# Splitting the clearing semaphore between the two phases so that the first input loads of the second phase start earlier

A Trainium2 kernel in raw Bass, reviewed for correctness before it was run.

## The reference

~~~python
import numpy as np
import jax
import jax.numpy as jnp
def _softmax(x, axis=-1):
    return jax.nn.softmax(x, axis=axis)
def _gelu(x):
    return jax.nn.gelu(x, approximate=True)
def _silu(x):
    return jax.nn.silu(x)
def _sigmoid(x):
    return jax.nn.sigmoid(x)
def _layernorm(x, axis=-1, eps=1e-05):
    m = jnp.mean(x, axis=axis, keepdims=True)
    v = jnp.var(x, axis=axis, keepdims=True)
    return (x - m) / jnp.sqrt(v + eps)
def _scatter_add(tgt, idx, src, axis=0):
    return tgt.at[idx].add(src)
def _segment_sum(src, seg, n):
    return jax.ops.segment_sum(src, seg, n)
kernel_name = 'mk_sandwich_d1_jaxref_r4_e6cff5'
def setup_inputs(seed: int=0):
    np.random.seed(seed)
    _w = jnp.asarray
    def _L0_attn_setup():
        import math
        import jax, jax.numpy as jnp
        import numpy as np
        A = 256
        H = 16
        HS = A // H
        M = 64
        ITERS = 6
        def split_heads(t):
            B, L, _ = t.shape
            return t.reshape(B, L, H, HS).transpose(0, 2, 1, 3)
        def moore_penrose_pinv(x, num_iter):
            abs_x = jnp.abs(x)
            col = abs_x.sum(axis=-1).max(axis=-1)
            row = abs_x.sum(axis=-2).max(axis=-1)
            z = jnp.swapaxes(x, -1, -2) / (col * row)[..., None, None]
            I = jnp.eye(x.shape[-1], dtype=x.dtype)
            for _ in range(num_iter):
                xz = x @ z
                z = 0.25 * z @ (13.0 * I - xz @ (15.0 * I - xz @ (7.0 * I - xz)))
            return z
        key = jax.random.key(seed)
        ks = jax.random.split(key, 6)
        x = jax.random.normal(ks[0], (4, 1024, A), dtype=jnp.float32)
        s = 1.0 / math.sqrt(A)
        Wk = jax.random.normal(ks[1], (A, A), dtype=jnp.float32) * s
        Wq = jax.random.normal(ks[2], (A, A), dtype=jnp.float32) * s
        Wv = jax.random.normal(ks[3], (A, A), dtype=jnp.float32) * s
        Wo = jax.random.normal(ks[4], (A, A), dtype=jnp.float32) * s
        bo = jnp.zeros((A,), dtype=jnp.float32)
        return {'x': x, 'Wk': Wk, 'Wq': Wq, 'Wv': Wv, 'Wo': Wo, 'bo': bo}
    _L0_attn_in = _L0_attn_setup()
    def _L0_ffn_setup():
        import jax, jax.numpy as jnp
        import numpy as np
        DIM = 256
        def _reference_tuple_inner(x, W_r, W_k, W_v, mu_r, mu_k):
            B, T, C = x.shape
            x_prev = jnp.concatenate([jnp.zeros((B, 1, C), x.dtype), x[:, :-1, :]], axis=1)
            xr = mu_r * x + (1.0 - mu_r) * x_prev
            xk = mu_k * x + (1.0 - mu_k) * x_prev
            r = jax.nn.sigmoid(jnp.einsum('btc,dc->btd', xr, W_r))
            k = jnp.einsum('btc,dc->btd', xk, W_k)
            k_act = jnp.square(jax.nn.relu(k))
            out = r * jnp.einsum('btc,dc->btd', k_act, W_v)
            new_state = x[:, -1, :]
            return (out, new_state)
        key = jax.random.key(seed)
        ks = jax.random.split(key, 6)
        B, T, C = (8, 512, DIM)
        x = jax.random.normal(ks[0], (B, T, C), dtype=jnp.float32)
        s = 1.0 / np.sqrt(C)
        W_r = jax.random.uniform(ks[1], (C, C), jnp.float32, -s, s)
        W_k = jax.random.uniform(ks[2], (C, C), jnp.float32, -s, s)
        W_v = jax.random.uniform(ks[3], (C, C), jnp.float32, -s, s)
        mu_r = jax.random.uniform(ks[4], (C,), jnp.float32)
        mu_k = jax.random.uniform(ks[5], (C,), jnp.float32)
        return {'x': x, 'W_r': W_r, 'W_k': W_k, 'W_v': W_v, 'mu_r': mu_r, 'mu_k': mu_k}
    _L0_ffn_in = _L0_ffn_setup()
    _d = {'L0_attn_x': _L0_attn_in['x'], 'L0_attn_Wk': _L0_attn_in['Wk'], 'L0_attn_Wq': _L0_attn_in['Wq'], 'L0_attn_Wv': _L0_attn_in['Wv'], 'L0_attn_Wo': _L0_attn_in['Wo'], 'L0_attn_bo': _L0_attn_in['bo'], 'L0_ffn_W_r': _L0_ffn_in['W_r'], 'L0_ffn_W_k': _L0_ffn_in['W_k'], 'L0_ffn_W_v': _L0_ffn_in['W_v'], 'L0_ffn_mu_r': _L0_ffn_in['mu_r'], 'L0_ffn_mu_k': _L0_ffn_in['mu_k']}
    _x0 = _d['L0_attn_x']
    _d['L0_attn_x'] = jax.random.normal(jax.random.fold_in(jax.random.key(seed), 1), (8, 2048, 256), dtype=_x0.dtype)
    del _x0
    return _d
def reference(L0_attn_x, L0_attn_Wk, L0_attn_Wq, L0_attn_Wv, L0_attn_Wo, L0_attn_bo, L0_ffn_W_r, L0_ffn_W_k, L0_ffn_W_v, L0_ffn_mu_r, L0_ffn_mu_k):
    def _L0_attn_ref(x, Wk, Wq, Wv, Wo, bo):
        import math
        import jax, jax.numpy as jnp
        import numpy as np
        A = 256
        H = 16
        HS = A // H
        M = 64
        ITERS = 6
        def split_heads(t):
            B, L, _ = t.shape
            return t.reshape(B, L, H, HS).transpose(0, 2, 1, 3)
        def moore_penrose_pinv(x, num_iter):
            abs_x = jnp.abs(x)
            col = abs_x.sum(axis=-1).max(axis=-1)
            row = abs_x.sum(axis=-2).max(axis=-1)
            z = jnp.swapaxes(x, -1, -2) / (col * row)[..., None, None]
            I = jnp.eye(x.shape[-1], dtype=x.dtype)
            for _ in range(num_iter):
                xz = x @ z
                z = 0.25 * z @ (13.0 * I - xz @ (15.0 * I - xz @ (7.0 * I - xz)))
            return z
        B, L, _ = x.shape
        k = split_heads(x @ Wk)
        q = split_heads(x @ Wq)
        v = split_heads(x @ Wv)
        q = q / math.sqrt(HS)
        denom = L // M
        q_l = q.reshape(B, H, M, denom, HS).sum(axis=-2) / denom
        k_l = k.reshape(B, H, M, denom, HS).sum(axis=-2) / denom
        s1 = jax.nn.softmax(jnp.einsum('bhld,bhmd->bhlm', q, k_l), axis=-1)
        s2 = jax.nn.softmax(jnp.einsum('bhmd,bhnd->bhmn', q_l, k_l), axis=-1)
        s3 = jax.nn.softmax(jnp.einsum('bhmd,bhld->bhml', q_l, k), axis=-1)
        z_star = moore_penrose_pinv(s2, ITERS)
        out = s1 @ (z_star @ (s3 @ v))
        out = out.transpose(0, 2, 1, 3).reshape(B, L, A)
        return out @ Wo + bo
    def _L0_ffn_ref(x, W_r, W_k, W_v, mu_r, mu_k):
        import jax, jax.numpy as jnp
        import numpy as np
        DIM = 256
        def _reference_tuple_inner(x, W_r, W_k, W_v, mu_r, mu_k):
            B, T, C = x.shape
            x_prev = jnp.concatenate([jnp.zeros((B, 1, C), x.dtype), x[:, :-1, :]], axis=1)
            xr = mu_r * x + (1.0 - mu_r) * x_prev
            xk = mu_k * x + (1.0 - mu_k) * x_prev
            r = jax.nn.sigmoid(jnp.einsum('btc,dc->btd', xr, W_r))
            k = jnp.einsum('btc,dc->btd', xk, W_k)
            k_act = jnp.square(jax.nn.relu(k))
            out = r * jnp.einsum('btc,dc->btd', k_act, W_v)
            new_state = x[:, -1, :]
            return (out, new_state)
        return _reference_tuple_inner(x, W_r, W_k, W_v, mu_r, mu_k)[0]
    x = L0_attn_x
    x = x + _layernorm(_L0_attn_ref(_layernorm(x, axis=-1), L0_attn_Wk, L0_attn_Wq, L0_attn_Wv, L0_attn_Wo, L0_attn_bo), axis=-1)
    x = x + _layernorm(_L0_ffn_ref(_layernorm(x, axis=-1), L0_ffn_W_r, L0_ffn_W_k, L0_ffn_W_v, L0_ffn_mu_r, L0_ffn_mu_k), axis=-1)
    return x
_drawn_inputs = setup_inputs
def setup_inputs(seed=0):
    import zlib
    import numpy as np
    out = dict(_drawn_inputs(seed))
    spreads = {'L0_attn_bo': (0.0, 0.1)}
    factors = {}
    for name, (base, spread) in spreads.items():
        noise = np.random.default_rng([zlib.crc32(name.encode()), seed]).standard_normal(out[name].shape)
        drawn = base * np.exp(spread * noise) if base else spread * noise
        out[name] = jnp.asarray(drawn.astype(out[name].dtype))
    for name, factor in factors.items():
        out[name] = (out[name] * factor).astype(out[name].dtype)
    return out
~~~

## The kernel before

This version passed the check below.

Parts that the change does not touch are left out, as marked.

~~~python
from contextlib import ExitStack
import concourse.bass as bass
from concourse import mybir
F32 = mybir.dt.float32
F16 = mybir.dt.float16
ALU = mybir.AluOpType
ACT = mybir.ActivationFunctionType
AX = mybir.AxisListType
P = 128
HALF = P // 2
def sandwich(nc, x, Wk, Wq, Wv, Wo, bo, W_r, W_k, W_v, mu_r, mu_k, out):
    B, L, A = x.shape
    H, HS, M, ITERS = 16, 16, 64, 6
    KB = A // P
    HB = H // KB
    PAIRS, PB = H // 2, H // 2 // KB
    CH = 512
    NC, NT = L // CH, CH // P
    DEN = L // M
    TM = P // DEN
    EPS = 1e-5
    QSCALE = HS ** -0.5
    assert HS * HB == P and M == HALF and NC == 4 and NT == 4
    ctx = ExitStack()
    with ctx:
        def sb(name, shape, dt=F32, c=ctx):
            return c.enter_context(nc.sbuf_tensor(name, shape, dt))
        def sem(name):
            return ctx.enter_context(nc.semaphore(name))
        bank = [ctx.enter_context(nc.psum_tensor(f"bank{i}", [P, 512], F32)) for i in range(2)]
        wide = [ctx.enter_context(nc.psum_tensor(f"wide{i}", [P, 1024], F32)) for i in range(2)]
        acc = [ctx.enter_context(nc.psum_tensor(f"acc{i}", [P, 512], F32)) for i in range(2)]
        lm_dram = nc.dram_tensor("landmarks", [B, P, 4 * KB * M], F16).ap()
        zt_dram = nc.dram_tensor("inverse", [B, P, PAIRS * M], F32).ap()
# ... lines 35 to 45 left out
        WS = 16.0
# ... lines 47 to 60 left out
        NCONST = 15
        NW = 7 + 1 + 2
        part1 = ctx.enter_context(ExitStack())
        GR = 4
        ROWS = range(GR)
        NTL = NC * NT
# ... lines 67 to 84 left out
        X = [sb(f"X{s}", [P, PAIRS, M], c=part1) for s in ROWS]
        XT = [sb(f"XT{s}", [P, PAIRS, M], c=part1) for s in ROWS]
# ... lines 87 to 94 left out
        XS, ZS, SS = 64.0, 16.0, 16.0
# ... lines 96 to 120 left out
        STATS = ([("st", 0), ("st", 1)] + [k for s in range(2, GR) for k in (("pw", s - 2), ("st", s))]
# ... lines 122 to 177 left out
        class Norm:
# ... lines 179 to 189 left out
            def stats(self, dve, src, g, c):
# ... lines 191 to 194 left out
                dve.wait_ge(self.stats_made, g + 1)
                if not (isinstance(g, int) and g < self.copies):
                    dve.wait_ge(self.applied, g + 1 - self.copies)
                hold(dve)
# ... lines 199 to 203 left out
                act.wait_ge(self.mv_made, g + 1)
                nc.scalar.activation(self.ln[:, :], self.mv[c % self.copies][:, :, 1], ACT.Ln,
                                     bias=EPS).then_inc(self.ln_made, 1)
                act.wait_ge(self.ln_made, g + 1)
                nc.scalar.activation(self.rstd[c % self.copies][:, :], self.ln[:, :], ACT.Exp,
                                     scale=-0.5).then_inc(self.rstd_made, 1)
            def apply(self, dve, dst, src, g, c):
                dve.wait_ge(self.rstd_made, g + 1)
                k = c % self.copies
                for t in range(NT):
                    ins = nc.vector.tensor_scalar(dst[:, t, :], src[:, t, :], self.mv[k][:, t, 0:1],
                                                  self.rstd[k][:, t:t + 1], ALU.subtract, ALU.mult)
                ins.then_inc(self.applied, 1)
        norm_x = Norm("norm_x", 2)
        norm_y = Norm("norm_y")
        norm_m = Norm("norm_m")
        norm_f = Norm("norm_f")
        setup2 = sem("setup2")
        x_in = [sem(f"x_in{i}") for i in range(2)]
        xhat_read = sem("xhat_read")
        bank_full = [sem(f"bank{i}_full") for i in range(2)]
        bank_drained = [sem(f"bank{i}_drained") for i in range(2)]
        wide_full = [sem(f"wide{i}_full") for i in range(2)]
        wide_drained = [sem(f"wide{i}_drained") for i in range(2)]
        acc_full = [sem(f"acc{i}_full") for i in range(2)]
        acc_drained = [sem(f"acc{i}_drained") for i in range(2)]
        x_hi = sem("x_hi")
        q_hi = sem("q_hi")
        k_hi = sem("k_hi")
        m3_max = sem("m3_max")
        q_bd_in = sem("q_bd_in")
        kA_bd_in = sem("kA_bd_in")
        kE_bd_in = sem("kE_bd_in")
        k_stack_in = sem("k_stack_in")
        q_stack_in = sem("q_stack_in")
        NKS = 3 * 4
        zt_in = sem("zt_in")
# ... lines 241 to 257 left out
        NEXT = ("X", "XA", "R", "A", "B1", "B2", "C1", "C2", "M", "F")
        PRO = [("X", 0), ("X", 1), ("XA", 0), ("R", 0), ("XA", 1), ("A", 0), ("X", 2), ("B1", 0), ("R", 1),
# ... lines 260 to 263 left out
        BODY = [("W", 0), ("D", 0), ("E", 0), ("V", 0), ("X", 0), ("H", 0), ("D", 1), ("O", 0), ("XA", 0),
# ... lines 265 to 274 left out
        LAST = [k for k in BODY if k[0] not in NEXT]
        USES = {"X": (0, 0, 0), "R": (1, 0, 0), "A": (2, 0, 1), "B1": (0, 1, 0), "B2": (0, 1, 0),
# ... lines 277 to 297 left out
        def part2_program(eng, stage):
# ... lines 299 to 302 left out
            with eng.Fori(0, B - 1) as b:
                base = [p + b * n for p, n in zip(pro_n, body_n)]
                at, _ = uses(BODY, base)
                for key in BODY:
                    if key[0] in stage:
                        stage[key[0]](at, b + 1 if key[0] in NEXT else b, key[1])
            base = [p + (B - 1) * n for p, n in zip(pro_n, body_n)]
            at, _ = uses(LAST, base)
# ... lines 311 to 314 left out
        def _(sp):
# ... lines 316 to 320 left out
            for w, src in enumerate([mu_r, mu_k]):
                sp.dma_start(mu[:, w, :], src.rearrange("(k p) -> p k", p=P),
                             allow_slow_non_contiguous=True).then_inc(weights_in, 16)
            with sp.Fori(0, B // GR) as i:
                for s in ROWS:
                    n = i * GR + s
                    sp.wait_ge(p_pooled, i * GR + max(s + 1 - NX1, 0))
                    hold(sp)
                    sp.dma_start(x1in[s % NX1][:, :, :], x[bass.ds(n, 1)].rearrange("a (t p) n -> p (a t) n", p=P))\
                        .then_inc(p_in[s], 16)
                for s in ROWS:
                    n = i * GR + s
                    sp.wait_ge(p_dve, of(dve_steps, i, "lmlo", s))
                    hold(sp)
                    sp.dma_start(lm_dram[bass.ds(n, 1)].rearrange("a p n -> p (a n)"),
                                 lm16[s][:, :, :, :].rearrange("p a k m -> p (a k m)")).then_inc(lm_out, 16)
            sp.wait_ge(lm_out, 16 * B)
            sp.wait_ge(zt_out, 16 * B)
            sp.wait_ge(p_pe, len(pe_steps) * B // GR)
            sp.wait_ge(setup2, 8)
            def load_q(b):
                load_bd(q_bd, False, 0, b, q_bd_in)
                src = lm_dram[bass.ds(b, 1)].rearrange("a p (t w k m) -> p (a t) w k m", t=2, w=2, k=KB)
                for slot, t in enumerate((0, 1, 0)):
                    for h in range(HB):
                        q, j = h // 2, h % 2
                        r = slice(32 * slot + HS * j, 32 * slot + HS * (j + 1))
                        sp.dma_start(q_stack[r, q::PB, j * M:(j + 1) * M],
                                     src[h * HS:(h + 1) * HS, t, 0, :, :]).then_inc(q_stack_in, 16)
            def load_bd(dst, lo, key, b, done):
                n = 2 if lo else 1
                src = lm_dram[bass.ds(b, 1)].rearrange("a p (t w k m) -> p (a t) w k m", t=2, w=2, k=KB)
                for h in range(HB):
                    r = slice(h * HS, (h + 1) * HS)
                    for t in range(n):
                        sp.dma_start(dst[r, t, :, h, :], src[r, t, key, :, :]).then_inc(done, 16)
            def load_x(b, c):
                if not (isinstance(b, int) and c < 2):
                    sp.wait_ge(norm_x.applied, b * NC + c - 1)
                    hold(sp)
                src = x[bass.ds(b, 1), c * CH:(c + 1) * CH, :].rearrange("a (t p) n -> p (a t) n", p=P)
                sp.dma_start(xin[c % 2][:, :, :], src).then_inc(x_in[c % 2], 16)
            def stage_X(at, b, c):
                if c == 0:
                    if not isinstance(b, int):
                        sp.wait_ge(m3_max, b)
                        hold(sp)
                    load_bd(kA_bd, False, 1, b, kA_bd_in)
                    if isinstance(b, int):
                        load_q(b)
                if isinstance(b, int):
                    load_x(b, c)
            def stage_XA(at, b, c):
                if not isinstance(b, int) and c < 2:
                    load_x(b, c + 2)
            def stage_B1(at, b, c):
                for k in range(KB):
                    sp.wait_ge(acc_drained[k], at["A", c].acc + 1)
                hold(sp)
                for slot, src in enumerate((kh, kh, kl)):
                    for q in range(PB):
                        sp.dma_start(k_stack[32 * slot:32 * slot + 32, q::PB, c * CH:(c + 1) * CH],
                                     src[32 * q:32 * q + 32, :, :]).then_inc(k_stack_in, 16)
            def stage_F(at, b, c):
                if c:
                    return
                if not isinstance(b, int):
                    sp.wait_ge(k_bd_free, b)
                    sp.wait_ge(zt_free, b)
                    hold(sp)
                load_bd(kE_bd, True, 1, b, kE_bd_in)
                sp.dma_start(zt[:, :, :].rearrange("p a m -> p (a m)"),
                             zt_dram[bass.ds(b, 1)].rearrange("a p n -> p (a n)")).then_inc(zt_in, 16)
            def stage_W(at, b, c):
                if not isinstance(b, int):
                    load_x(b + 1, 0)
                    load_x(b + 1, 1)
                    sp.wait_ge(q_bd_free, b + 1)
                    hold(sp)
                    load_q(b + 1)
            def stage_E(at, b, c):
                sp.wait_ge(xm_made, b * NC + c)
                hold(sp)
                src = x[bass.ds(b, 1), c * CH:(c + 1) * CH, :].rearrange("a (t p) n -> p (a t) n", p=P)
                sp.dma_start(xres[:, :, :], src).then_inc(res_in[c % 2], 16)
            def stage_GA(at, b, c):
                sp.wait_ge(fin_made, b * NC + c + 1)
                hold(sp)
                dst = out[bass.ds(b, 1), c * CH:(c + 1) * CH, :].rearrange("a (t p) n -> p (a t) n", p=P)
# ... lines 410 to 415 left out
        def _(pool):
# ... lines 417 to 422 left out
            g.memset(neg_sel[:, :, :], 0.0).then_inc(const_made, 1)
            pool.wait_ge(const_made, 6)
            g.affine_select(out=ident[:, :], in_=ident[:, :], compare_op=ALU.not_equal, fill=1.0, base=0,
                            pattern=[[-1, P]], channel_multiplier=1).then_inc(const_made, 1)
            o = M - TM
            g.affine_select(out=pool_w[:, :], in_=pool_w[:, :], compare_op=ALU.is_ge, fill=0.0, base=DEN * o,
                            pattern=[[-DEN, 2 * M - TM]], channel_multiplier=1).then_inc(const_made, 1)
            pool.wait_ge(const_made, 8)
            g.affine_select(out=pool_w[:, :], in_=pool_w[:, :], compare_op=ALU.is_ge, fill=0.0,
                            base=DEN - 1 - DEN * o, pattern=[[DEN, 2 * M - TM]],
                            channel_multiplier=-1).then_inc(const_made, 1)
            g.affine_select(out=head_mask[:, :], in_=head_mask[:, :], compare_op=ALU.is_ge, fill=0.0, base=0,
                            pattern=[[-HS, HB]], channel_multiplier=1).then_inc(const_made, 1)
            pool.wait_ge(const_made, 10)
            g.affine_select(out=head_mask[:, :], in_=head_mask[:, :], compare_op=ALU.is_ge, fill=0.0,
                            base=HS - 1, pattern=[[HS, HB]], channel_multiplier=-1).then_inc(const_made, 1)
            op = ones_pair[:, :].rearrange("p (h d) -> p h d", h=2)
            g.affine_select(out=op, in_=op, compare_op=ALU.is_ge, fill=0.0, base=0,
                            pattern=[[-M, 2], [0, HS]], channel_multiplier=1).then_inc(const_made, 1)
            pool.wait_ge(const_made, 12)
            g.affine_select(out=op, in_=op, compare_op=ALU.is_ge, fill=0.0, base=M - 1,
                            pattern=[[M, 2], [0, HS]], channel_multiplier=-1).then_inc(const_made, 1)
            ns = neg_sel[:, :, :].rearrange("k p (j m) -> k p j m", j=2)
            g.affine_select(out=ns, in_=ns, compare_op=ALU.not_equal, fill=-1.0, base=0,
                            pattern=[[-2, PAIRS], [-1, 2], [0, M]], channel_multiplier=1).then_inc(const_made, 1)
            pool.wait_ge(const_made, 7)
            g.tensor_tensor(eye[:, :], ident[:, 0:M], ident[:, M:P], ALU.add).then_inc(const_made, 1)
            for s in ROWS:
                for t in (XT_bd, ST_bd, ZT_bd):
                    g.memset(t[s][:, :, :, :], 0.0).then_inc(p_zero, 1)
            pool.wait_ge(p_pe, len(pe_steps) * B // GR)
            pool.wait_ge(p_dve, len(dve_steps) * B // GR)
            pool.wait_ge(lm_out, 16 * B)
            pool.wait_ge(zt_out, 16 * B)
            g.memset(q_bd[:, :, :, :, :], 0.0).then_inc(setup2, 1)
            g.memset(kA_bd[:, :, :, :, :], 0.0).then_inc(setup2, 1)
            g.memset(kE_bd[:, :, :, :, :], 0.0).then_inc(setup2, 1)
            g.memset(wbd[:, :, :, :], 0.0).then_inc(setup2, 1)
            g.memset(q_stack[:, :, :], 0.0).then_inc(setup2, 1)
            pool.wait_ge(setup2, 5)
            g.memset(k_stack[3 * 32:P, :, :], 0.0).then_inc(setup2, 1)
            pool.wait_ge(setup2, 6)
            g.memset(k_stack[3 * 32:3 * 32 + 1, :, :], 1.0).then_inc(setup2, 1)
            pool.wait_ge(setup2, 7)
            g.memset(m1T[:, :], 0.0).then_inc(setup2, 1)
            def stage_OA(at, b, c):
                n = b * NC + c
                pool.wait_ge(res_in[c % 2], 16 * (b * 2 + c // 2 + 1))
                pool.wait_ge(norm_y.applied, n + 1)
                pool.wait_ge(fin_made, b * NC + max(c - 2, 0))
                g.tensor_tensor(xm[c % 3][:, :, :], yy[:, :, :], xres[:, :, :],
                                ALU.add).then_inc(xm_made, 1)
            def stage_T(at, b, c):
                u, n = at["T", c].bank, b * NC + c
                pool.wait_ge(xk_made, n)
                pool.wait_ge(carry, n + 1)
                for k in range(KB):
                    pool.wait_ge(bank_drained[k], u + 1)
                g.tensor_tensor(xkT[:, :, :], x2T[:, :, 1:CH + 1], x2T[:, :, 0:CH],
                                ALU.subtract).then_inc(dx_made, 1)
            def stage_GA(at, b, c):
                pool.wait_ge(norm_f.applied, b * NC + c + 1)
                g.tensor_tensor(ob[c % 2][:, :, :], ob[c % 2][:, :, :], xm[c % 3][:, :, :],
                                ALU.add).then_inc(fin_made, 1)
            part2_program(pool, {"OA": stage_OA, "T": stage_T, "GA": stage_GA})
        @block.scalar
        def _(act):
# ... lines 490 to 496 left out
            for w, src in enumerate((wq, wk, wv)):
                sc.activation(w16[:, w, 0, :, :], src[:, :, :], ACT.Copy, scale=WS).then_inc(w16_hi, 1)
            with act.Fori(0, B // GR) as i:
                for s in ROWS:
                    act.wait_ge(p_dve, of(dve_steps, i, "mv", s))
                    sc.activation(ln1[s][:, :], mv1[s][:, :, 1], ACT.Ln, bias=EPS).then_inc(p_act, 1)
                    act.wait_ge(p_act, of(act_steps, i, "ln", s))
                    sc.activation(rstd1[s][:, :], ln1[s][:, :], ACT.Exp, scale=-0.5).then_inc(p_act, 1)
                for s in ROWS:
                    act.wait_ge(p_pe, of(pe_steps, i, "lT", s))
                    sc.activation(xlT[s][:, :, :], pb[s][1][:, 0:KB * M].rearrange("p (k m) -> p k m", k=KB),
                                  ACT.Copy).then_inc(p_act, 1)
                for s in ROWS:
                    act.wait_ge(p_pe, of(pe_steps, i, "qk", s))
                    qk = pb[s][0][:, 0:2 * KB * M].rearrange("p (a k m) -> p a k m", a=2, k=KB)
                    sc.activation(qlT[s][:, 0, :, :], qk[:, 0, :, :], ACT.Copy, scale=QSCALE).then_inc(p_act, 1)
                    sc.activation(qlT[s][:, 1, :, :], qk[:, 1, :, :], ACT.Copy).then_inc(p_act, 1)
                    act.wait_ge(p_act, of(act_steps, i, "kl", s))
                    act.wait_ge(lm_out, 16 * GR * i)
                    sc.activation(lm16[s][:, 0:2, :, :], qlT[s][:, :, :, :], ACT.Copy).then_inc(p_act, 1)
                for s in ROWS:
                    act.wait_ge(p_dve, of(dve_steps, i, "shift", s))
                    sc.activation(X[s][:, :, :], X[s][:, :, :], ACT.Exp).then_inc(p_act, 1)
                for s in ROWS:
                    act.wait_ge(p_pe, of(pe_steps, i, "XT", s))
                    sc.activation(XT[s][:, :, :], pm(pb[s][0]), ACT.Copy).then_inc(p_act, 1)
                    act.wait_ge(p_act, of(act_steps, i, "XT", s))
                    sc.activation(ST_d[s][:, :, 0, :], XT[s][:, :, :], ACT.Copy, scale=XS).then_inc(p_act, 1)
                for s in ROWS:
                    act.wait_ge(p_dve, of(dve_steps, i, "gXT", s))
                    sc.activation(Z_d[s][:, :, 0, :], XT[s][:, :, :], ACT.Copy, scale=ZS).then_inc(p_act, 1)
                    sc.activation(ZT_d[s][:, :, 0, :], X[s][:, :, :], ACT.Copy, scale=ZS).then_inc(p_act, 1)
                def high(name, it, s, dst, src, scale):
                    act.wait_ge(p_pe, of(pe_steps, i, name, it, s))
                    sc.activation(dst[s][:, :, 0, :], pm(src), ACT.Copy, scale=scale).then_inc(p_act, 1)
                for it in range(ITERS):
                    for s in ROWS:
                        high("S", it, s, ST_d, pb[s][0], SS / (XS * ZS))
                    if it < ITERS - 1:
                        for s in ROWS:
                            if it == 0:
                                act.wait_ge(p_dve, of(dve_steps, i, "ZTlo", s))
                            else:
                                act.wait_ge(p_dve, of(dve_steps, i, "ZTlo", it - 1, s))
                            act.wait_ge(p_zero, 3 * GR)
                            for j in range(2):
                                r = slice(j * HALF, (j + 1) * HALF)
                                ins = sc.activation(ZT_bd[s][r, :, :, j * M:(j + 1) * M], ZT_d[s][r, :, :, :], ACT.Copy)
                            ins.then_inc(p_act, 1)
                    for s in ROWS:
                        high("T2", it, s, ST_d, pb[s][1], -1.0 / SS)
# ... lines 548 to 553 left out
                for s in ROWS:
                    n = i * GR + s
                    act.wait_ge(p_dve, of(dve_steps, i, "ZTlo", ITERS - 1, s))
                    hold(act)
                    act.dma_start(zt_dram[bass.ds(n, 1)].rearrange("a p n -> p (a n)"),
                                  X[s][:, :, :].rearrange("p a m -> p (a m)")).then_inc(zt_out, 16)
            act.wait_ge(p_pe, len(pe_steps) * B // GR)
            act.wait_ge(p_dve, len(dve_steps) * B // GR)
            act.wait_ge(lm_out, 16 * B)
            act.wait_ge(zt_out, 16 * B)
            def stage_X(at, b, c):
                if not (isinstance(b, int) and c < 2):
                    act.wait_ge(norm_x.applied, b * NC + c - 1)
                norm_x.root(act, b * NC + c, c)
# ... lines 568 to 587 left out
            def stage_F(at, b, c):
                u = at["F", 0].wide
                for t in range(c * NT, (c + 1) * NT):
                    act.wait_ge(wide_full[t % 2], u + t // 2 + 1)
                    if t >= 2:
                        act.wait_ge(e3_read, b * (NC * NT - 1) + t - 1)
                    sc.activation(e3[t % 2][:, :], wide[t % 2][:, :], ACT.Exp).then_inc(wide_drained[t % 2], 1)
            def stage_W(at, b, c):
                a = at["W", 0].acc
                act.wait_ge(acc_full[0], a + 1)
                sc.activation(uT[:, :], acc[0][:, 0:KB * P], ACT.Copy).then_inc(acc_drained[0], 1)
                act.wait_ge(acc_full[1], a + 1)
                sc.activation(rs3[:, :], acc[1][:, 0:256], ACT.Copy).then_inc(acc_drained[1], 1)
            def stage_V(at, b, c):
                u = at["V", 0].bank
                for j in range(2):
                    r = slice(j * HALF, (j + 1) * HALF)
                    act.wait_ge(bank_full[j], u + 1)
                    act.wait_ge(setup2, 8)
                    sc.activation(wbd[r, :, j, :], bank[j][r, 0:PAIRS * HS].rearrange("p (a d) -> p a d", a=PAIRS),
                                  ACT.Copy).then_inc(bank_drained[j], 1)
            def stage_D(at, b, c):
                u = at["D", c]
                for j in range(2):
                    act.wait_ge(bank_full[j], u.bank + 1)
                    sc.activation(m1T[0:H, j * 256:(j + 1) * 256], bank[j][0:H, 0:256],
                                  ACT.Copy).then_inc(bank_drained[j], 1)
            def stage_E(at, b, c):
                u = at["E", c]
                for j in range(PAIRS // 2):
                    act.wait_ge(wide_full[j % 2], u.wide + j // 2 + 1)
                    sc.activation(p1[:, 2 * j:2 * j + 2, :], wide[j % 2][:, :].rearrange("p (a n) -> p a n", a=2),
                                  ACT.Exp).then_inc(wide_drained[j % 2], 1)
            def stage_H(at, b, c):
                u, n = at["H", c].bank, b * NC + c
                for k in range(KB):
                    act.wait_ge(bank_full[k], u + 1)
# ... lines 625 to 668 left out
        def _(dve):
# ... lines 670 to 683 left out
            with dve.Fori(0, B // GR) as i:
                def done(*k):
                    dve.wait_ge(p_dve, of(dve_steps, i, *k))
                for name, s in STATS:
                    if name == "pw":
                        dve.wait_ge(p_act, of(act_steps, i, "rstd", s))
                        if s >= 2:
                            dve.wait_ge(p_pooled, i * GR + s - 1)
                        v.tensor_tensor(pw[s % 2][:, :].rearrange("p (t c) -> p t c", t=NTL)[:, :, 0:TM],
                                        pool_w[:, M - TM:M].unsqueeze(1).to_broadcast([P, NTL, TM]),
# ... lines 694 to 705 left out
                for s in ROWS:
                    dve.wait_ge(p_pooled, i * GR + s + 1)
                    v.bn_stats(stl[s][:, :], pb[s][0][0:M, 0:A]).then_inc(p_dve, 1)
                    done("stl", s)
# ... lines 710 to 714 left out
                for s in ROWS:
                    dve.wait_ge(p_act, of(act_steps, i, "lm", s))
                    v.tensor_tensor(lm16[s][:, 2:4, :, :], qlT[s][:, :, :, :], lm16[s][:, 0:2, :, :],
                                    ALU.subtract).then_inc(p_dve, 1)
# ... lines 719 to 725 left out
                for s in ROWS:
                    dve.wait_ge(p_pe, of(pe_steps, i, "logits", s))
                    dve.wait_ge(zt_out, 16 * GR * i)
                    v.tensor_reduce(mx[s][:, :], pm(pb[s][1]), AX.X, ALU.max).then_inc(p_dve, 1)
                    done("max", s)
                    v.tensor_tensor(X[s][:, :, :], pm(pb[s][1]), mx[s][:, :].unsqueeze(2).to_broadcast(full),
                                    ALU.subtract).then_inc(p_dve, 1)
                for s in ROWS:
                    dve.wait_ge(p_act, of(act_steps, i, "exp", s))
                    v.tensor_reduce(rsum1[s][:, :], X[s][:, :, :], AX.X, ALU.add).then_inc(p_dve, 1)
                    done("sum", s)
# ... lines 737 to 742 left out
                def low(hi_key, dst, src, scale):
                    dve.wait_ge(p_act, of(act_steps, i, *hi_key))
                    v.scalar_tensor_tensor(out=dst[:, :, 1, :], in0=src, scalar=scale, in1=dst[:, :, 0, :],
                                           op0=ALU.mult, op1=ALU.subtract).then_inc(p_dve, 1)
                def blocks(lo_key, dst, src):
                    dve.wait_ge(p_zero, 3 * GR)
                    done(*lo_key)
                    for j in range(2):
# ... lines 751 to 753 left out
                for s in ROWS:
                    dve.wait_ge(p_act, of(act_steps, i, "XT", s))
                    v.tensor_reduce(rc1[s][:, 1, :], XT[s][:, :, :], AX.X, ALU.add).then_inc(p_dve, 1)
                    low(("XThi", s), ST_d[s], XT[s][:, :, :], XS)
# ... lines 758 to 779 left out
                for it in range(ITERS):
# ... lines 781 to 788 left out
                    for s in ROWS:
                        if it < ITERS - 1:
                            low(("Z", it, s), Z_d[s], pm(pb[s][1]), 0.25 / SS)
                            low(("ZT", it, s), ZT_d[s], pm(pb[s][0]), 0.25 / SS)
                        else:
                            dve.wait_ge(p_pe, of(pe_steps, i, "ZT", it, s))
                            v.tensor_scalar(X[s][:, :, :], pm(pb[s][0]), 0.25 / (SS * ZS), None,
                                            ALU.mult).then_inc(p_dve, 1)
            dve.wait_ge(p_act, len(act_steps) * B // GR)
            dve.wait_ge(p_pe, len(pe_steps) * B // GR)
            dve.wait_ge(lm_out, 16 * B)
            dve.wait_ge(zt_out, 16 * B)
# ... lines 801 to 803 left out
            def stage_XA(at, b, c):
                if not (isinstance(b, int) and c < 2):
                    dve.wait_ge(xhat_read, b * NC + c - 1)
                norm_x.apply(dve, xhat[c % 2], xin[c % 2], b * NC + c, c)
# ... lines 808 to 821 left out
                    v.scalar_tensor_tensor(out=kl[:, k, :], in0=acc[k][:, :], scalar=1.0 / WS, in1=kh[:, k, :],
                                           op0=ALU.mult, op1=ALU.subtract).then_inc(acc_drained[k], 1)
            def row_maxima(at, b, c, half):
                u = at[f"B{half + 1}", c]
                for j in (2 * half, 2 * half + 1):
                    dve.wait_ge(wide_full[j % 2], u.wide + 1)
                    v.tensor_reduce(m3[:, 2 * j:2 * j + 2, c], wide[j % 2][:, :].rearrange("p (a n) -> p a n", a=2),
                                    AX.X, ALU.max).then_inc(wide_drained[j % 2], 1)
            def token_maxima(at, b, c, half):
                u = at[f"C{half + 1}", c]
                for t in (2 * half, 2 * half + 1):
                    dve.wait_ge(wide_full[t % 2], u.wide + 1)
                    v.tensor_reduce(m1[:, c * NT + t, :], wide[t % 2][:, :].rearrange("p (h m) -> p h m", h=H),
                                    AX.X, ALU.max).then_inc(wide_drained[t % 2], 1)
            def stage_M(at, b, c):
                u = at["M", 0]
                dve.wait_ge(wide_drained[1], u.wide)
                v.tensor_reduce(m3m[:, :], m3[:, :, :], AX.X, ALU.max).then_inc(m3_max, 1)
                dve.wait_ge(setup2, 8)
                for k in range(KB):
                    dve.wait_ge(bank_full[k], u.bank + 1)
                    v.tensor_scalar(q_stack[3 * 32:P, k * PB:(k + 1) * PB, :],
                                    bank[k][3 * 32:P, :].rearrange("p (a n) -> p a n", a=PB), -1.0, None,
                                    ALU.mult).then_inc(bank_drained[k], 1)
            def stage_W(at, b, c):
                u = at["W", 0].bank
                dve.wait_ge(bank_full[1], u + 1)
                v.reciprocal(rr3[:, :], bank[1][:, 0:PAIRS]).then_inc(bank_drained[1], 1)
                dve.wait_ge(bank_full[0], u + 1)
                dve.wait_ge(bank_drained[1], u + 1)
                for j in range(2):
                    r = slice(j * HALF, (j + 1) * HALF)
                    ins = v.tensor_tensor(un[r, :, :],
                                          bank[0][r, 0:KB * P].rearrange("p (a h d) -> p a h d", h=2, d=HS)[:, :, j, :],
                                          rr3[r, :].unsqueeze(2).to_broadcast([HALF, PAIRS, HS]), ALU.mult)
                ins.then_inc(bank_drained[0], 1)
            def stage_H(at, b, c):
# ... lines 859 to 920 left out
        def _(pe):
# ... lines 922 to 949 left out
            with pe.Fori(0, B // GR) as i:
                for s in ROWS:
                    pe.wait_ge(p_dve, of(dve_steps, i, "pw", s))
                    for t in range(NTL):
                        ins = mm(pb[s][0][0:M, 0:A], pw[s % 2][:, t * M:(t + 1) * M], x1in[s % NX1][:, t, :],
                                 start=(t == 0), stop=(t == NTL - 1))
                    ins.then_inc(p_pooled, 1)
                for s in ROWS:
                    pe.wait_ge(p_dve, of(dve_steps, i, "xl", s))
                    hold(pe)
                    for k in range(KB):
                        ins = tr(pb[s][1][:, k * M:(k + 1) * M], xl[s][:, k * P:(k + 1) * P], ident[0:M, 0:M])
                    ins.then_inc(p_pe, 1)
                for s in ROWS:
                    pe.wait_ge(p_act, of(act_steps, i, "xlT", s))
                    for a, w in enumerate((wq, wk)):
                        for o in range(KB):
# ... lines 967 to 970 left out
                for s in ROWS:
                    pe.wait_ge(p_dve, of(dve_steps, i, "qbd", s))
                    for a in range(PAIRS):
                        k, j = a // PB, a % PB
# ... lines 975 to 978 left out
                for s in ROWS:
                    pe.wait_ge(p_dve, of(dve_steps, i, "X", s))
                    hold(pe)
                    heads(pb[s][0], X[s], lambda r, a: ident[r, r]).then_inc(p_pe, 1)
                for s in ROWS:
                    pe.wait_ge(p_dve, of(dve_steps, i, "cs", s))
                    for a in range(2):
                        ins = tr(pb[s][1][0:PAIRS, a * P:(a + 1) * P], rc1[s][:, a, :], ident[:, :])
                    ins.then_inc(p_pe, 1)
                for s in ROWS:
                    pe.wait_ge(p_dve, of(dve_steps, i, "gb", s))
                    mm(pb[s][1][:, 0:PAIRS], gb[s][:, :, :].rearrange("p h m -> p (h m)"), ident[0:PAIRS, 0:PAIRS],
                       start=True, stop=True).then_inc(p_pe, 1)
                for it in range(ITERS):
                    for s in ROWS:
                        key = ("ZTlo", s) if it == 0 else ("ZTlo", it - 1, s)
                        pe.wait_ge(p_dve, of(dve_steps, i, *key))
                        product(pb[s][0], XT_bd[s], Z_d[s]).then_inc(p_pe, 1)
                    for s in ROWS:
                        pe.wait_ge(p_dve, of(dve_steps, i, "Sbd", it, s))
                        product(pb[s][1], ST_bd[s], ST_d[s],
                                [(lambda a: ident16[:, :], eye15[:, :]),
                                 (lambda a: ST_bd[s][:, a, 0, :], eye7[:, :]),
                                 (lambda a: ST_bd[s][:, a, 1, :], eye7[:, :])]).then_inc(p_pe, 1)
                    for s in ROWS:
                        pe.wait_ge(p_dve, of(dve_steps, i, "T2lo", it, s))
                        product(pb[s][0], ST_bd[s], ST_d[s],
                                [(lambda a: ident16[:, :], eye13[:, :])]).then_inc(p_pe, 1)
                    for s in ROWS:
                        pe.wait_ge(p_dve, of(dve_steps, i, "T3bd", it, s))
                        if it < ITERS - 1:
                            pe.wait_ge(p_act, of(act_steps, i, "ZTbd", it, s))
                            product(pb[s][1], ZT_bd[s], ST_d[s]).then_inc(p_pe, 1)
                        product(pb[s][0], ST_bd[s], ZT_d[s]).then_inc(p_pe, 1)
            pe.wait_ge(p_act, len(act_steps) * B // GR)
            pe.wait_ge(p_dve, len(dve_steps) * B // GR)
            pe.wait_ge(w16_lo, 3)
            TERMS = [(k, wt, xt) for k in range(KB) for wt, xt in ((0, 0), (0, 1), (1, 0))]
# ... lines 1017 to 1087 left out
            def stage_F(at, b, c):
                u = at["F", 0]
                NTL = NC * NT
                def sums(t):
# ... lines 1092 to 1101 left out
                    for a in range(PAIRS):
                        k, q = a // PB, a % PB
                        ins = mm(acc[0][32 * q:32 * q + 32, k * P:(k + 1) * P], vv[:, t, 32 * a:32 * a + 32],
                                 e3[t % 2][:, a * P:(a + 1) * P], start=(first and k == 0), stop=last,
                                 skip_group_check=True)
                    ins.then_inc(acc_full[0] if last else e3_read, 1)
                if c == 0:
                    for k in range(KB):
# ... lines 1110 to 1257 left out
_INS = ["L0_attn_x", "L0_attn_Wk", "L0_attn_Wq", "L0_attn_Wv", "L0_attn_Wo", "L0_attn_bo", "L0_ffn_W_r",
        "L0_ffn_W_k", "L0_ffn_W_v", "L0_ffn_mu_r", "L0_ffn_mu_k"]
def kernel(**inputs):
# ... lines 1261 to 1265 left out
    for name in _INS:
        a = np.ascontiguousarray(inputs[name])
        arrays[f"in_{name}"] = a
        args.append(nc.dram_tensor(f"in_{name}", a.shape, mybir.dt.from_np(a.dtype), kind="ExternalInput").ap())
    shape = inputs["L0_attn_x"].shape
    args.append(nc.dram_tensor("out", shape, F32, kind="ExternalOutput").ap())
# ... lines 1272 to 1274 left out
~~~

## The change

The second phase used to start only when Pool had cleared every block-diagonal and stacked operand, because the sync queue waited for all eight `setup2` increments. The change gives the two early block-diagonal buffers a semaphore `bd_cleared` and the query stack a semaphore `stack_cleared`, and leaves the rest on `setup2`. The sync queue now waits directly for the first phase's engines, loads the first x chunk at once, and waits for the clears before the DMAs that need them. Pool's memsets are reordered so that the buffers needed first are cleared first.

~~~diff
--- before.py
+++ after.py
@@ -218,8 +218,10 @@
         norm_y = Norm("norm_y")
         norm_m = Norm("norm_m")
         norm_f = Norm("norm_f")
         setup2 = sem("setup2")
+        bd_cleared = sem("bd_cleared")
+        stack_cleared = sem("stack_cleared")
         x_in = [sem(f"x_in{i}") for i in range(2)]
         xhat_read = sem("xhat_read")
         bank_full = [sem(f"bank{i}_full") for i in range(2)]
         bank_drained = [sem(f"bank{i}_drained") for i in range(2)]
@@ -336,11 +338,14 @@
                                  lm16[s][:, :, :, :].rearrange("p a k m -> p (a k m)")).then_inc(lm_out, 16)
             sp.wait_ge(lm_out, 16 * B)
             sp.wait_ge(zt_out, 16 * B)
             sp.wait_ge(p_pe, len(pe_steps) * B // GR)
-            sp.wait_ge(setup2, 8)
+            sp.wait_ge(p_dve, len(dve_steps) * B // GR)
+            sp.wait_ge(p_act, len(act_steps) * B // GR)
             def load_q(b):
                 load_bd(q_bd, False, 0, b, q_bd_in)
+                if isinstance(b, int):
+                    sp.wait_ge(stack_cleared, 1)
                 src = lm_dram[bass.ds(b, 1)].rearrange("a p (t w k m) -> p (a t) w k m", t=2, w=2, k=KB)
                 for slot, t in enumerate((0, 1, 0)):
                     for h in range(HB):
                         q, j = h // 2, h % 2
@@ -364,12 +369,16 @@
                 if c == 0:
                     if not isinstance(b, int):
                         sp.wait_ge(m3_max, b)
                         hold(sp)
+                    else:
+                        load_x(b, c)
+                        sp.wait_ge(bd_cleared, 2)
                     load_bd(kA_bd, False, 1, b, kA_bd_in)
                     if isinstance(b, int):
+                        load_x(b, 1)
                         load_q(b)
-                if isinstance(b, int):
+                elif isinstance(b, int) and c >= 2:
                     load_x(b, c)
             def stage_XA(at, b, c):
                 if not isinstance(b, int) and c < 2:
                     load_x(b, c + 2)
@@ -387,8 +396,10 @@
                 if not isinstance(b, int):
                     sp.wait_ge(k_bd_free, b)
                     sp.wait_ge(zt_free, b)
                     hold(sp)
+                else:
+                    sp.wait_ge(setup2, 3)
                 load_bd(kE_bd, True, 1, b, kE_bd_in)
                 sp.dma_start(zt[:, :, :].rearrange("p a m -> p (a m)"),
                              zt_dram[bass.ds(b, 1)].rearrange("a p n -> p (a n)")).then_inc(zt_in, 16)
             def stage_W(at, b, c):
@@ -453,19 +464,17 @@
             pool.wait_ge(p_pe, len(pe_steps) * B // GR)
             pool.wait_ge(p_dve, len(dve_steps) * B // GR)
             pool.wait_ge(lm_out, 16 * B)
             pool.wait_ge(zt_out, 16 * B)
-            g.memset(q_bd[:, :, :, :, :], 0.0).then_inc(setup2, 1)
-            g.memset(kA_bd[:, :, :, :, :], 0.0).then_inc(setup2, 1)
+            g.memset(kA_bd[:, :, :, :, :], 0.0).then_inc(bd_cleared, 1)
+            g.memset(q_bd[:, :, :, :, :], 0.0).then_inc(bd_cleared, 1)
+            g.memset(q_stack[:, :, :], 0.0).then_inc(stack_cleared, 1)
             g.memset(kE_bd[:, :, :, :, :], 0.0).then_inc(setup2, 1)
             g.memset(wbd[:, :, :, :], 0.0).then_inc(setup2, 1)
-            g.memset(q_stack[:, :, :], 0.0).then_inc(setup2, 1)
-            pool.wait_ge(setup2, 5)
+            g.memset(m1T[:, :], 0.0).then_inc(setup2, 1)
             g.memset(k_stack[3 * 32:P, :, :], 0.0).then_inc(setup2, 1)
-            pool.wait_ge(setup2, 6)
+            pool.wait_ge(setup2, 4)
             g.memset(k_stack[3 * 32:3 * 32 + 1, :, :], 1.0).then_inc(setup2, 1)
-            pool.wait_ge(setup2, 7)
-            g.memset(m1T[:, :], 0.0).then_inc(setup2, 1)
             def stage_OA(at, b, c):
                 n = b * NC + c
                 pool.wait_ge(res_in[c % 2], 16 * (b * 2 + c // 2 + 1))
                 pool.wait_ge(norm_y.applied, n + 1)
@@ -602,9 +611,9 @@
                 u = at["V", 0].bank
                 for j in range(2):
                     r = slice(j * HALF, (j + 1) * HALF)
                     act.wait_ge(bank_full[j], u + 1)
-                    act.wait_ge(setup2, 8)
+                    act.wait_ge(setup2, 5)
                     sc.activation(wbd[r, :, j, :], bank[j][r, 0:PAIRS * HS].rearrange("p (a d) -> p a d", a=PAIRS),
                                   ACT.Copy).then_inc(bank_drained[j], 1)
             def stage_D(at, b, c):
                 u = at["D", c]
@@ -836,9 +845,10 @@
             def stage_M(at, b, c):
                 u = at["M", 0]
                 dve.wait_ge(wide_drained[1], u.wide)
                 v.tensor_reduce(m3m[:, :], m3[:, :, :], AX.X, ALU.max).then_inc(m3_max, 1)
-                dve.wait_ge(setup2, 8)
+                dve.wait_ge(setup2, 5)
+                dve.wait_ge(stack_cleared, 1)
                 for k in range(KB):
                     dve.wait_ge(bank_full[k], u.bank + 1)
                     v.tensor_scalar(q_stack[3 * 32:P, k * PB:(k + 1) * PB, :],
                                     bank[k][3 * 32:P, :].rearrange("p (a n) -> p a n", a=PB), -1.0, None,
~~~

## The check

The check is the build for the chip, then a run in the instruction-level simulator with its race detector on. The run must end, and the outputs must be finite and agree with the reference within bounds. The ways it can end:

A. it passes
B. a data race: two accesses to the same memory (SBUF, PSUM or DRAM) that nothing orders, a PSUM bank conflict among them
C. a semaphore race: a wait that different increments can meet, or an increment or clear that is not ordered with a wait and can change what the wait sees
D. deadlock or hang: instructions wait on each other for ever, whether the build finds the cycle, the simulator stops, or the run times out
E. NaN or inf turns up in an output or on the way
F. wrong values: finite, but they differ from the reference by more than the check allows
G. a read of memory that was never written or still holds another tile's data, or an access out of bounds
H. the build refuses the kernel: no space, an operand or instruction that the hardware rules do not allow, or a check of the builder such as low-precision accumulation
I. the chip stops the program with an error

## The review, before the run

**Reuse of first-phase memory.** Second-phase buffers may lie over first-phase tensors. The old `sp.wait_ge(setup2, 8)` covered PE, DVE and both DMA outputs through Pool. The new code waits for `lm_out`, `zt_out`, `p_pe`, `p_dve` and `p_act` at their final counts.
- Pool's first-phase zeroing is covered, because DVE and Act wait `p_zero, 3 * GR` before later steps.
- The x loads of the first phase are consumed by engines whose final counts are awaited.
- So `load_x(b, 0)` may run before any Pool memset.

**Counts.**
- `bd_cleared`: kA_bd 1, q_bd 2; awaited at 2.
- `stack_cleared`: q_stack 1; awaited at 1.
- `setup2`: kE_bd 1, wbd 2, m1T 3, k_stack rows 96–127 4, the row of ones 5. The waits are 3, 4 and 5, and all can be reached.
- The three visible waits for 8 are all replaced. An 8 left in an elided line would hang, but none is visible.

**Partial wait.** `sp.wait_ge(setup2, 3)` lets later memsets be in flight. All five increments come from Pool in program order. The kernel already reads `p_dve` and `p_act` in mid-stream in the same way, so 3 means kE_bd, wbd and m1T are done.

**kA_bd, q_bd.** Pool clears, sync waits `bd_cleared, 2`, then `load_bd` writes the diagonal blocks. PE should read after `kA_bd_in` or `q_bd_in`, so the zeros are ordered too.

**q_stack.** `load_q` waits `stack_cleared` in the prologue before writing rows 0–95. DVE's `stage_M` waits for it before writing rows 96–127. Loop trips call `load_q` with a non-integer batch and need no second clear.

**k_stack.** The B1 DMAs write rows 0–95 and Pool clears rows 96–127, so they are disjoint and need no wait between them. Pool waits `setup2, 4` before writing the ones over the zeros. PE no longer gets these rows ordered through sync. The remaining path is `setup2, 5` in DVE's `stage_M`, then `bank_drained`, then PE. PE needs that same wait to read the negated maxima in q_stack, so `stage_F` should have it.

**m1T.** This place deserves the least trust. Act's `stage_D` writes `m1T[0:H, ...]` with no `setup2` wait of its own, and D 0 precedes V 0 in `BODY`. The order comes from bank reuse. DVE passes `setup2, 5` in M of the prologue, then drains the banks in M and W. PE must see those drains before D refills the banks, and Act waits `bank_full`. Value 5 includes m1T at 3, so the write follows the memset.

**wbd, kE_bd.** `stage_V` waits `setup2, 5` before writing wbd. kE_bd is loaded after `setup2, 3` in the prologue. Later trips wait for `k_bd_free` and `zt_free` as before.

**Loads of x.** In the prologue, chunks 0 and 1 are both issued from X 0, and the `elif` branch loads only chunks 2 and 3. Each chunk is loaded once. `x_in[0]` and `x_in[1]` get one early load each, and chunk 2 still waits for `norm_x.applied` 1. Loop trips keep the loads in XA and W; the new `elif` does nothing there.

**Deadlock.** Pool's clears depend only on first-phase counts. Nothing in the first phase waits for sync's second-phase work, so the new waits form no cycle.

**Build and numerics.** Two semaphores are added and no storage. Memset shapes and start partitions are unchanged, and so is all arithmetic. The new sync waits have no `hold`, but the old `setup2, 8` wait before static DMAs had none either.

The remaining doubt is in elided PE and Act code that may have relied on the old blanket wait.

A 0.88, B 0.06, C 0.02, D 0.02, E 0.003, F 0.007, G 0.005, H 0.004, I 0.001.

Forecast: A

## The result

The version failed with a data race.

~~~text
RaceCondition: Serialization hazard (Pool instruction with Q7 core 6 writing SBUF partitions 96-111 then Pool instruction with Q7 core 0 writing SBUF partitions 96-111): the earlier instruction is Pool instruction #38 and engine Pool is only synchronized with Pool instructions through #32 when the current instruction issues; two Q7 cores both reading, or both writing, the same 16 SBUF partitions at the same time can corrupt data and hang the Pool engine (seen on trn2 hardware). Make the Pool engine wait for the earlier instruction's completion before it issues the current one.
Earlier instruction:
I-708 :  PL Memset out=[dt.float16@m1T_set:[[512, 128], [1, 512]]] mode=Const constant=0  update:S[setup2]++1
Current instruction:
I-709 :  PL Memset out=[dt.float16@k_stack_set+1572864:[[16384, 32], [1, 16384]]] mode=Const constant=0  update:S[setup2]++1
~~~

## The repair

A later version passed the same check. Against the failing version:

~~~diff
--- before.py
+++ after.py
@@ -465,18 +465,19 @@
             pool.wait_ge(p_dve, len(dve_steps) * B // GR)
             pool.wait_ge(lm_out, 16 * B)
             pool.wait_ge(zt_out, 16 * B)
             g.memset(kA_bd[:, :, :, :, :], 0.0).then_inc(bd_cleared, 1)
             g.memset(q_bd[:, :, :, :, :], 0.0).then_inc(bd_cleared, 1)
             g.memset(q_stack[:, :, :], 0.0).then_inc(stack_cleared, 1)
             g.memset(kE_bd[:, :, :, :, :], 0.0).then_inc(setup2, 1)
             g.memset(wbd[:, :, :, :], 0.0).then_inc(setup2, 1)
             g.memset(m1T[:, :], 0.0).then_inc(setup2, 1)
+            pool.wait_ge(setup2, 3)
             g.memset(k_stack[3 * 32:P, :, :], 0.0).then_inc(setup2, 1)
             pool.wait_ge(setup2, 4)
             g.memset(k_stack[3 * 32:3 * 32 + 1, :, :], 1.0).then_inc(setup2, 1)
             def stage_OA(at, b, c):
                 n = b * NC + c
                 pool.wait_ge(res_in[c % 2], 16 * (b * 2 + c // 2 + 1))
                 pool.wait_ge(norm_y.applied, n + 1)
                 pool.wait_ge(fin_made, b * NC + max(c - 2, 0))
                 g.tensor_tensor(xm[c % 3][:, :, :], yy[:, :, :], xres[:, :, :],
~~~

## Why

The fault is a missing wait inside Pool's clearing sequence. The change reordered the memsets and left these two next to each other:

`g.memset(m1T[:, :], 0.0).then_inc(setup2, 1)`
`g.memset(k_stack[3 * 32:P, :, :], 0.0).then_inc(setup2, 1)`

The first covers 128 partitions: the tool prints `[512, 128]`. The second covers 32 partitions, printed as `[16384, 32]` at offset 1572864. That offset is 96 × 16384, so it starts at partition 96.

By the tool's message, partitions 96–111 are written by Q7 core 6 in the first memset and by Q7 core 0 in the second. A core's share is evidently counted from the instruction's own start partition. The full-height memset gives core 6 its seventh group of 16 rows. The memset that starts at 96 gives core 0 its first group, which is the same 16 SBUF partitions.

The Trainium skill's "GPSIMD Engine Reference" says that a core begins the next Pool instruction when its own share of the current one is done, and that nothing holds it back for the other cores except what an instruction's own implementation does. So core 0 can finish rows 0–15 of `m1T` and start on rows 96–111 of `k_stack` while core 6 is still writing rows 96–111 of `m1T`.

The bytes do not overlap, since the two are different tensors. The checker objects to two cores writing the same 16 partitions at the same time.

The count in the message fits. Six memsets run from `kA_bd` to `m1T` with no Pool wait between them. If `m1T` is #38, the first of the six is #33, and Pool is synchronized only through #32.

The version before had three waits here:
- `pool.wait_ge(setup2, 5)` stood between five memsets of other buffers and the narrow `k_stack` memset. This is the wait that mattered.
- `pool.wait_ge(setup2, 6)` ordered the zeros before the ones in the same rows. The change keeps it, renumbered to 4.
- `pool.wait_ge(setup2, 7)` stood between the one-row memset of ones at partition 96 and the full-height `m1T`. Moving `m1T` ahead of the narrow memsets removed the need for it at that spot.

The change dropped the first without a replacement.

The repair adds one line, `pool.wait_ge(setup2, 3)`, before the narrow memset. The value 3 is reached only after `kE_bd`, `wbd` and `m1T` have incremented, because the fourth increment cannot now be issued earlier. The three memsets before those increment other semaphores. Each core takes its shares in order, so by the skill's account of completion they are finished too.

This cures the fault, because Pool now really waits for the earlier writes before it issues the narrow one.

The new semaphores, the earlier loads of x, the direct waits on `p_dve` and `p_act`, and the renumbered waits in `stage_V` and `stage_M` have nothing to do with the failure. All of them stay in the version that passes.

The evidence does not show by how much the two memsets overlap. It also does not show whether this run's numbers would have been wrong, since the detector stopped it first.

## On a chip

Possibly: the tool message says that two Q7 cores writing the same 16 partitions at once "can corrupt data and hang the Pool engine (seen on trn2 hardware)". The Trainium skill's "GPSIMD Engine Reference" supports the missing barrier between cores and reports stale reads, but the harm from write against write rests on the tool message alone. No chip run of this kernel is shown.

## The review in hindsight

The review forecast A and gave B 0.06. It missed the fault at two steps.

On the partial wait it wrote "All five increments come from Pool in program order." That order is enough for `sp.wait_ge(setup2, 3)`, as it is for the mid-stream reads of `p_dve` and `p_act`. But it did not ask whether one Pool instruction may overlap the next.

Under build and numerics it wrote "Memset shapes and start partitions are unchanged". That is true of each memset, but their order and the waits between them had changed. A narrow memset starting at partition 96 now followed a full-height one with no wait between them.

The printed diff held the clue. The deleted `pool.wait_ge(setup2, 5)` stood between memsets of different buffers, so no shared bytes explained it. Asking why it was there points to the eight cores, although the rule that a core's share is counted from the start partition is seen first in the tool message. The review compared the clearing of `k_stack` rows 96–127 with the B1 DMAs, the memset of ones and PE's reads, and not with the memset issued just before it.

It named `m1T` as the place of least trust, and `m1T` is one side of the race. Its reason, the write in `stage_D`, was a different one, and the pair that failed was never examined. Its remaining doubt was placed in elided PE and Act code, while the fault lay in printed Pool lines.

## What to carry to other kernels

When Pool instructions are reordered or a Pool wait is removed, compare the start partition and height of every two Pool instructions that have no completion wait between them, adjacent or not, as well as their addresses. A Pool instruction starting at partition 96 can give rows 96–111 to a different Q7 core than a 128-partition one does, so if both write or both read those rows, the two need a completion wait or an explicit drain between them even when they touch different tensors. Before deleting a wait that orders no shared bytes, find out what else it was ordering.
